# Modulated transformer layer with iterative attention and a block-quantised feed-forward product

A Trainium2 kernel in raw Bass, and a series of changes to it. Each change is traced through the code, then its result is given.

The rows are handled as 16 groups of 512 in a software pipeline: peeled steps -3 to 0, a loop of three iterations of four steps each, and peeled steps 13 to 15. The sync engine loads and stores, Pool adds and scales rows, ACT normalises and splits operands, PE transposes and multiplies, and DVE quantises and adds the residual. Each step has four slots, and the attention over the first 16 rows of each batch element is threaded through them: `before` parts at step 0, `attend` in the loop, `after` parts in the last steps. That attention shares the PSUM regions `ba` and `bb` between its products. Counted semaphores order everything between the engines.

## The inputs

The reference program's inputs, by name, type and shape:

~~~text
L0_attn_x: float32 [8, 1024, 512]
L0_attn_Wq: float32 [512, 512]
L0_attn_bq: float32 [512]
L0_attn_Wk: float32 [512, 512]
L0_attn_Wv: float32 [512, 512]
L0_attn_bv: float32 [512]
L0_attn_Wo: float32 [512, 512]
L0_attn_bo: float32 [512]
L0_attn_lna_w: float32 [512]
L0_attn_lnc_w: float32 [32]
L0_attn_lnd_w: float32 [32]
L0_attn_Wlq: float32 [32, 32]
L0_attn_blq: float32 [32]
L0_attn_Wlk: float32 [32, 32]
L0_attn_blk: float32 [32]
L0_attn_Wlv: float32 [32, 32]
L0_attn_blv: float32 [32]
L0_attn_temp: float32 []
L0_attn_threshold: float32 []
L0_attn_factor: float32 []
L0_ffn_weight: float32 [512, 512]
L0_ffn_bias: float32 [512]
L0_c: float32 [8, 512]
L0_wmod: float32 [512, 3072]
~~~

## The kernel

This version passes the check below. Parts that the changes do not touch are left out, as marked.

~~~python
from contextlib import ExitStack
import concourse.bass as bass
from concourse import mybir
F32 = mybir.dt.float32
F32R = mybir.dt.float32r
BF16 = mybir.dt.bfloat16
FP8 = mybir.dt.float8e4
ALU = mybir.AluOpType
ACT = mybir.ActivationFunctionType
AX = mybir.AxisListType.X
B, T, D = 8, 1024, 512
HEADS, HD, E, ITERS = 16, 32, 16, 3
P = 128
NC = D // P
TILES = 4
GROUPS = B * T // (P * TILES)
QB = 32
NB = D // QB
EPS = 1e-5
HALF = 2
V, C, SB, GB, GBIAS, CA, SA, GA = range(8)
def build(nc, x, xh, WqT, WkT, WvT, WoT, bo, lna, BDs, rows, columns, masks, w, bias, cT, wmod, ident, out):
    mod_dram = nc.dram_tensor("mod_scratch", (B, 8, D), F32, kind="Internal").ap()
    gbT_dram = nc.dram_tensor("gbT_scratch", (B, P, 8), F32, kind="Internal").ap()
    xg = x.rearrange("b (g p j) d -> (b g) p j d", p=P, j=TILES)
    og = out.rearrange("b (g p j) d -> (b g) p j d", p=P, j=TILES)
    with ExitStack() as ctx:
        def sb(name, shape, dt=F32):
            return ctx.enter_context(nc.sbuf_tensor(name, shape, dt))
        def sem(name):
            return ctx.enter_context(nc.semaphore(name))
        XIN = sb("XIN", [P, TILES, D])
        X1 = sb("X1", [P, 4, TILES, D])
        U = sb("U", [P, 2, TILES, D])
        OUT = sb("OUT", [P, 2, TILES, D])
        Q8 = sb("Q8", [P, 2, HALF, D], FP8)
        XH = sb("XH", [P, 2, NC, D], F32R)
        XL = sb("XL", [P, 2, NC, D], F32R)
        WH = sb("WH", [P, NC, D], F32R)
        WL = sb("WL", [P, NC, D], F32R)
        YT = sb("YT", [P, NC, D])
# ... lines 42 to 63 left out
        SH = sb("SH", [P, NC, P], F32R)
        SL = sb("SL", [P, NC, P], F32R)
        mv = sb("mv", [P, 2])
        col = sb("col", [P, 24])
        LNC, LND, BLK, BLV, BQ, BV, TEMP, THR, FAC, GM = 0, 1, 2, 3, 4, 8, 12, 13, 14, 16
        aux = sb("aux", [P, 8])
        BD = sb("BD", [P, 4, P])
# ... lines 71 to 90 left out
        MODS = list(mod_w)
# ... lines 92 to 99 left out
        ps = ctx.enter_context(nc.psum_tensor("ps", [P, 8, D], F32))
        XT_BANK, OT_BANK, YN_BANK = 0, 2, 4
# ... lines 102 to 140 left out
        class Step:
            def __init__(self, i, off, peeled):
                self.i, self.off, self.peeled = i, off, peeled
            def has(self, k):
                return not self.peeled or 0 <= self.off + k < GROUPS
            def group(self, k=0):
                return 4 * self.i + (self.off + k)
            def count(self, n, k, m):
                return 4 * n * self.i + (n * (self.off + k) + m)
            def batch(self, k):
                return 2 * self.i + (self.off + k) // 2
            def uses(self, k, slots):
                return (4 // slots) * self.i + (self.off + k) // slots
            def arrived(self, k):
                return 16 * self.i + 16 * ((self.off + k) // 4 + 1)
            def round(self, n=1, m=1):
                return n * self.i + m
            def place(self, o):
                return 4 * (self.off - 1) + o if not self.peeled else None
            def stores(self, k):
                return 32 * self.i + 16 * ((self.off + k) // 2)
            def slot(self, k, n):
                return (self.off + k) % n
            def parity(self, k):
                return (self.off + k) // 2 % 2
        def steps(eng, step):
            for t in range(-3, 1):
                step(Step(0, t, True))
            with eng.Fori(0, ITERS) as i:
                for r in range(4):
                    step(Step(i, 1 + r, False))
            for t in range(GROUPS - 3, GROUPS):
                step(Step(0, t, True))
        @block.sync
        def _(sp):
            def mod_row(buf, b, which, signal):
                sp.dma_start(buf, mod_dram[bass.ds(b, 1), which, :].to_broadcast([P, D])
                             ).then_inc(signal, 16)
            def load_gb(buf, b, signal):
                sp.dma_start(buf, gbT_dram[bass.ds(b, 1)].rearrange("a p n -> (a p) n")
                             ).then_inc(signal, 16)
            def chunked(a):
                return a.rearrange("(k p) n -> p k n", p=P)
            def load_mod(i):
                n = MODS[i]
                sp.dma_start(mod_w[n], chunked(wmod[:, n * D:(n + 1) * D])).then_inc(wmod_in[i], 16)
            sp.dma_start(cTs[:], cT.rearrange("(k p) b -> p k b", p=P)).then_inc(c_loaded, 16)
            load_mod(0)
            sp.dma_start(borow, bo[None, :].to_broadcast([B, D])).then_inc(vec_in, 16)
            sp.dma_start(birow, bias[None, :].to_broadcast([B, D])).then_inc(vec_in, 16)
            sp.dma_start(idf[:], ident).then_inc(small_in, 16)
            sp.dma_start(Wf, w.rearrange("(c p) k -> p c k", p=P)).then_inc(w_in, 16)
            sp.dma_start(XIN[:], xg[0]).then_inc(x_loaded, 16)
            load_mod(1)
            sp.dma_start(xs[:], xh).then_inc(head_in, 16)
            sp.dma_start(col[:, 0:20], columns).then_inc(head_in, 16)
            sp.dma_start(BD[:], BDs).then_inc(head_in, 16)
            sp.dma_start(lrow[:], rows).then_inc(head_in, 16)
            sp.dma_start(mk[:], masks).then_inc(head_in, 16)
            sp.wait_ge(v_row_done, 1)
            sp.dma_start(mod_dram[:, V, :], mrow[V]).then_inc(v_row_out, 16)
            load_mod(2)
            sp.wait_ge(v_row_out, 16)
            for b in range(2):
                mod_row(v_bc[:, b, :], b, V, v_in[b])
            sp.dma_start(X1[:, 1, :, :], xg[1]).then_inc(x_loaded_1, 16)
            load_mod(3)
            load_mod(4)
            def vector_loads():
                sp.wait_ge(cs_rows_done, 1)
                sp.dma_start(mod_dram[:, C:SB + 1, :], early[0:B, C:SB + 1, :]).then_inc(cs_rows_out, 16)
                sp.wait_ge(cs_rows_out, 16)
                for b in range(2):
                    mod_row(c_bc[:, b, :], b, C, c_in[b])
                    mod_row(sb_bc[:, b, :], b, SB, sb_in[b])
                load_mod(5)
                sp.dma_start(row_bc[:], lna[None, :].to_broadcast([P, D])).then_inc(lna_in, 16)
                sp.wait_ge(mod_mm, 6)
                sp.dma_start(Wb[:], chunked(WqT)).then_inc(wq_in, 16)
            def late_vectors():
                sp.wait_ge(gb_cp, 1)
                sp.dma_start(gbT_dram.rearrange("b p n -> p b n"), gbTs).then_inc(gbT_out, 16)
                sp.wait_ge(rows2_done, 1)
                sp.dma_start(mod_dram[:, GB, :], mrow[GB]).then_inc(scratch2_out, 16)
                sp.dma_start(mod_dram[:, GBIAS:GA + 1, :], late[0:B, :, :]).then_inc(scratch2_out, 16)
                sp.wait_ge(gbT_out, 16)
                load_gb(gbT[:, 0, :], 0, gb_in[0])
                sp.wait_ge(scratch2_out, 32)
                for b in range(B):
                    sp.dma_start(msp[E * b:E * b + E, 0:2, :], mod_dram[b:b + 1, CA:CA + 2, :].to_broadcast([E, 2, D])
                                 ).then_inc(msp_in, 16)
                sp.dma_start(Wk, chunked(WkT)).then_inc(wk_in, 16)
            def step(s):
                if s.off == GROUPS - 3:
                    sp.wait_ge(v_mm, 1)
                    sp.dma_start(Wb[:], chunked(WoT)).then_inc(wo_in, 16)
                    sp.dma_start(row_bc[:], bo[None, :].to_broadcast([P, D])).then_inc(bo_in, 16)
                    for b in range(B):
                        sp.dma_start(msp[E * b:E * b + E, 0:1, :], mod_dram[b:b + 1, GA:GA + 1, :].to_broadcast([E, 1, D])
                                     ).then_inc(msp2_in, 16)
                        sp.dma_start(msp[E * b:E * b + E, 1:5, :], mod_dram[b:b + 1, 1:5, :].to_broadcast([E, 4, D])
                                     ).then_inc(msp2_in, 16)
                if s.has(3) and not (s.peeled and s.off < -1):
                    sp.wait_ge(x1_done, s.count(2, 1 if s.peeled and s.off == -1 else 2, 2))
                    sp.dma_start(XIN[:], xg[bass.ds(s.group(3), 1)].rearrange("a p j d -> (a p) j d")
                                 ).then_inc(x_loaded, 16)
                if s.off % 2 == 1 and s.off >= 1:
                    if s.has(3):
                        bp = s.parity(3)
                        sp.wait_ge(x1_done, s.count(2, 0, 2))
                        mod_row(v_bc[:, bp, :], s.batch(3), V, v_in[bp])
                        sp.wait_ge(u_done, s.count(2, 0, 2))
                        mod_row(c_bc[:, bp, :], s.batch(3), C, c_in[bp])
                        sp.wait_ge(h_done, s.count(2, 0, 2))
                        mod_row(sb_bc[:, bp, :], s.batch(3), SB, sb_in[bp])
                    if s.has(1):
                        sp.wait_ge(yt_done, s.count(4, -1, 4))
                        load_gb(gbT[:, s.parity(1), :], s.batch(1), gb_in[s.parity(1)])
                if s.has(-1):
                    sp.wait_ge(o_done, s.count(4, -1, 4))
                    sp.dma_start(og[bass.ds(s.group(-1), 1)].rearrange("a p j d -> (a p) j d"),
                                 OUT[:, s.slot(-1, 2), :, :]).then_inc(stored[s.slot(-1, 2)], 16)
                if s.peeled and s.off == -3:
                    vector_loads()
                if s.peeled and s.off == -1:
                    late_vectors()
                if s.peeled and s.off == 0:
                    sp.wait_ge(q_mm, 1)
                    sp.dma_start(Wb[:], chunked(WvT)).then_inc(wv_in, 16)
            steps(sp, step)
            sp.wait_ge(o_done, 4 * GROUPS)
            sp.dma_start(og[GROUPS - 1], OUT[:, (GROUPS - 1) % 2, :, :]).then_inc(stored[(GROUPS - 1) % 2], 16)
            for slot in range(2):
                sp.wait_ge(stored[slot], 16 * GROUPS // 2)
            sp.wait_ge(head_out, 1)
            for b in range(B):
                sp.dma_start(out[b, 0:E, :], xs[E * b:E * b + E, :]).then_inc(head_stored, 16)
            sp.wait_ge(head_stored, 16 * B)
        @block.gpsimd
        def _(pool):
            nc.gpsimd.memset(ones[:], 1.0).then_inc(cleared, 1)
            nc.gpsimd.memset(eps[:], EPS).then_inc(zeroed, 1)
            nc.gpsimd.memset(prev[:], 0.0).then_inc(zeroed, 1)
            nc.gpsimd.memset(att[:], 0.0).then_inc(zeroed, 1)
            nc.gpsimd.memset(tsc[:, 5, 1:ITERS], 1.0).then_inc(zeroed, 1)
            nc.gpsimd.memset(tsc[:, 5, 0:1], 0.0).then_inc(zeroed, 1)
            def spread(a):
                return a.unsqueeze(1).to_broadcast([P, HALF, D])
            def halves(s, k):
                return [U[:, s.slot(k, 2), HALF * h:HALF * (h + 1), :] for h in range(2)]
            def scale_rows(s, k):
                bp = s.parity(k)
                pool.wait_ge(c_in[bp], s.arrived(k))
                for h, v in enumerate(halves(s, k)):
                    pool.wait_ge(z_done, s.count(4, k, HALF * (h + 1)))
                    nc.gpsimd.tensor_tensor(v, v, spread(c_bc[:, bp, :]), ALU.mult).then_inc(u_done, 1)
            def shift_rows(s, k):
                bp = s.parity(k)
                pool.wait_ge(sb_in[bp], s.arrived(k))
                for h, v in enumerate(halves(s, k)):
                    pool.wait_ge(u_done, s.count(2, k, h + 1))
                    nc.gpsimd.tensor_tensor(v, v, spread(sb_bc[:, bp, :]), ALU.add).then_inc(h_done, 1)
            def add_attn_bias(s, k):
                bp = s.parity(k)
                pool.wait_ge(v_in[bp], s.arrived(k))
                if s.peeled and s.off + k == 1:
                    pool.wait_ge(x_loaded_1, 16)
                else:
                    pool.wait_ge(x_loaded, 16 if s.peeled and s.off + k == 0 else s.count(16, k, 0))
                if not s.peeled or s.off + k >= 4:
                    pool.wait_ge(o_done, s.count(4, k - 4, 4))
                x_in = X1[:, 1, :, :] if s.peeled and s.off + k == 1 else XIN
                for h in range(2):
                    j = slice(HALF * h, HALF * (h + 1))
                    nc.gpsimd.tensor_tensor(X1[:, s.slot(k, 4), j, :], x_in[:, j, :], spread(v_bc[:, bp, :]),
                                            ALU.add).then_inc(x1_done, 1)
            def step(s):
                if s.has(3):
                    add_attn_bias(s, 3)
                if s.has(2):
                    scale_rows(s, 2)
                    shift_rows(s, 2)
            steps(pool, step)
        @block.scalar
        def _(act):
            A = nc.scalar
            act.wait_ge(c_loaded, 16)
            A.activation(cE[:], cTs[:], ACT.Exp, scale=-1.0).then_inc(exp_c, 1)
            def copy_mod(i):
                act.wait_ge(mod_mm, i + 1)
                A.copy(mods[MODS[i]], ps[0:B, i % 2, :]).then_inc(mod_cp, 1)
            for i in range(3):
                copy_mod(i)
            def chunked(bank):
                return bank.rearrange("p (c r) -> p c r", c=NC)
            def norm_std(n):
                act.wait_ge(var_done, n + 1)
                A.activation(st[:, 1, n:n + 1], st[:, 0, n:n + 1], ACT.Sqrt).then_inc(std_done, 1)
            def high_parts(s, k, c):
                if c == 0 and (not s.peeled or s.off + k >= 2):
                    act.wait_ge(ot_done, s.count(4, k - 2, 4))
                act.wait_ge(xt_done, s.count(4, k, c + 1))
                A.activation(XH[:, s.slot(k, 2), c, :], ps[:, XT_BANK + c % 2, :],
                             ACT.Identity).then_inc(xh_done, 1)
            def normalise(s, k):
                sl = s.slot(k, 2)
# ... lines 347 to 352 left out
            def sums(s, k, h):
                act.wait_ge(x1_done, s.count(2, k, h + 1))
                for j in range(HALF * h, HALF * (h + 1)):
                    A.activation(unused[:, j, :], X1[:, s.slot(k, 4), j, :], ACT.Identity,
                                 accum_out=total[:, j:j + 1]).then_inc(sum_done, 1)
            def deviations(s, k, h):
                sl = s.slot(k, 2)
                if h == 0:
                    act.wait_ge(sum_done, s.count(4, k, 4))
                    A.activation(negm[:, sl, :], total[:], ACT.Identity, scale=-1.0 / D).then_inc(mean_done, 1)
                    act.wait_ge(mean_done, s.count(1, k, 1))
                for j in range(HALF * h, HALF * (h + 1)):
                    A.activation(unused[:, j, :], X1[:, s.slot(k, 4), j, :], ACT.Square, bias=negm[:, sl, j:j + 1],
                                 accum_out=ss[:, j:j + 1]).then_inc(ss_done, 1)
                if h == 1:
                    act.wait_ge(ss_done, s.count(4, k, 4))
                    A.activation(sd[:, sl, :], ss[:], ACT.Sqrt, scale=1.0 / D, bias=eps[:]).then_inc(sd_done, 1)
            def scale_output(s, o):
                bp = s.parity(0)
# ... lines 372 to 378 left out
            def attend(s, n):
                if n == 0:
                    act.wait_ge(qc_mm, s.round())
                    A.activation(qc, chunked(ba), ACT.Identity, bias=aux[:, 0:1]).then_inc(qc_cp, 1)
                    A.activation(sq[:, 0, :], ba, ACT.Square, bias=aux[:, 0:1]).then_inc(qc_cp, 1)
                    act.wait_ge(kc_mm, s.round())
                    A.activation(sq[:, 1, :], bb, ACT.Square).then_inc(kc_sq, 1)
                elif n == 2:
                    act.wait_ge(lvar_done, s.round())
                    A.activation(st[:, 2, :], st[:, 1, :], ACT.Sqrt).then_inc(lstd_done, 1)
                elif n == 3:
                    act.wait_ge(knT_mm, s.round())
                    A.activation(knT, chunked(bb), ACT.Identity, scale=aux[:, 1:2]).then_inc(knT_cp, 1)
                    act.wait_ge(vn_mm, s.round())
                    A.copy(vn, ba).then_inc(vn_cp, 1)
                elif n == 4:
                    act.wait_ge(kv_mm, s.round(2, 1))
                    A.activation(kT, chunked(ba), ACT.Identity, bias=col[:, BLK:BLK + 1]).then_inc(kT_ready, 1)
                    act.wait_ge(kv_mm, s.round(2, 2))
                    A.activation(vT, chunked(bb), ACT.Identity, bias=col[:, BLV:BLV + 1]).then_inc(vT_ready, 1)
                elif n == 10:
                    act.wait_ge(sub_done, s.round())
                    A.activation(ex, lg, ACT.Exp).then_inc(ex_done, 1)
            def before(n):
                if n == 0:
                    act.wait_ge(hT_mm, 1)
                    A.copy(hT, chunked(ba)).then_inc(hT_cp, 1)
                elif n == 2:
                    act.wait_ge(k_mm, 1)
                    A.activation(kT, chunked(ba), ACT.Identity, scale=float(HD) ** -0.25).then_inc(kT_ready, 1)
                elif n == 3:
                    act.wait_ge(v_mm, 1)
                    for c in range(NC):
                        a = A.activation(vT[:, c, :], bb[:, c * P:(c + 1) * P], ACT.Identity,
                                         bias=col[:, BV + c:BV + c + 1])
                    a.then_inc(vT_ready, 1)
            def after(n):
                if n == 0:
                    act.wait_ge(attT_mm, 1)
                    A.copy(hT, chunked(ba)).then_inc(attT_cp, 1)
                elif n == 3:
                    norm_std(2)
                elif n == 4:
                    act.wait_ge(sxT_mm, 1)
                    A.activation(SH[:], chunked(ba), ACT.Identity).then_inc(sxh_cp, 1)
            def step(s):
                if s.has(2):
                    normalise(s, 2)
                if s.peeled and s.off == -2:
                    for k in range(NC):
                        act.wait_ge(wt_mm, k + 1)
                        A.activation(WH[:, k, :], ps[:, 2 + k, :], ACT.Identity).then_inc(wt_high, 1)
                    for i in range(3, 6):
                        copy_mod(i)
                for o in range(NC):
                    if s.has(0):
                        scale_output(s, o)
                    if s.has(1) and o in (1, 2):
                        high_parts(s, 1, 2 * o - 2)
                        high_parts(s, 1, 2 * o - 1)
                    if s.has(3) and o == 3:
                        deviations(s, 3, 1)
                    if s.has(0):
                        if not s.peeled:
                            attend(s, s.place(o))
                        elif s.off == 0:
                            before(o)
                        else:
                            after(4 * (s.off - (GROUPS - 3)) + o)
                    if s.has(3) and o < 2:
                        sums(s, 3, o)
                    elif s.has(3) and o == 2:
                        deviations(s, 3, 0)
                if s.peeled and s.off == -1:
                    act.wait_ge(t_ok, 1)
                    A.activation(tsc[:, 4, :], tsc[:, 3, :], ACT.Sqrt).then_inc(t_sqrt, 1)
                    norm_std(0)
                    norm_std(1)
            steps(act, step)
        @block.tensor
        def _(pe):
            M, TR = nc.tensor.matmul, nc.tensor.transpose
            def modulation(i):
                pe.wait_ge(wmod_in[i], 16)
                if i >= 2:
                    pe.wait_ge(mod_cp, i - 1)
                for k in range(NC):
                    m = M(ps[0:B, i % 2, :], cE[:, k, :], mod_w[MODS[i]][:, k, :], start=k == 0, stop=k == NC - 1)
                m.then_inc(mod_mm, 1)
            def turn(dst, src, signal):
                for k in range(NC):
                    m = TR(dst[:, k * P:(k + 1) * P], src[:, k * P:(k + 1) * P], idf[:])
                m.then_inc(signal, 1)
# ... lines 472 to 476 left out
            for k in range(NC):
                for c in range(NC):
                    m = TR(ps[:, 2 + k, c * P:(c + 1) * P], Wf[:, c, k * P:(k + 1) * P], idf[:])
                m.then_inc(wt_mm, 1)
            for i in range(3, 6):
                modulation(i)
# ... lines 483 to 488 left out
            pe.wait_ge(rows_ok, 2)
            M(ba[:, 0:1], lrow[0:1, 0, :], ones[0:1, 0:1], start=True, stop=True).then_inc(blq_mm, 1)
            def transposes(s, k, c):
                if not s.peeled or s.off + k > 0 or c >= 2:
                    pe.wait_ge(xh_done, s.count(4, k, c - 1))
                    pe.wait_ge(xl_done, s.count(4, k, c - 1))
                else:
                    pe.wait_ge(mod_cp, 6)
                for j in range(TILES):
                    if c == 0 and j % HALF == 0:
                        pe.wait_ge(xd_done, s.count(2, k, j // HALF + 1))
                    m = TR(ps[:, XT_BANK + c % 2, j * P:(j + 1) * P], U[:, s.slot(k, 2), j, c * P:(c + 1) * P], idf[:])
                m.then_inc(xt_done, 1)
            def product(s, o):
# ... lines 503 to 509 left out
                for k in range(NC):
                    if o == 0:
                        pe.wait_ge(xh_done, s.count(4, 0, k + 1))
                    M(bank, WH[:, k, oc], XH[:, sl, k, :], start=k == 0, stop=False)
                    M(bank, WL[:, k, oc], XH[:, sl, k, :], start=False, stop=False)
                for k in range(NC):
                    if o == 0:
                        pe.wait_ge(xl_done, s.count(4, 0, k + 1))
                    m = M(bank, WH[:, k, oc], XL[:, sl, k, :], start=False, stop=k == NC - 1)
                m.then_inc(ot_done, 1)
            def back(s, k, o):
                pe.wait_ge(yt_done, s.count(4, k, o + 1))
                if not s.peeled or s.off + k > 0 or o >= 2:
                    pe.wait_ge(o_done, s.count(4, k, o - 1))
                for j in range(TILES):
                    m = TR(ps[:, YN_BANK + o % 2, j * P:(j + 1) * P], YT[:, o, j * P:(j + 1) * P], idf[:])
                m.then_inc(yn_done, 1)
            def project(bank, state, dg, row, signal):
                for c in range(NC):
                    r = slice(c * P, (c + 1) * P)
                    M(bank[:, r], ones[0:1, :], lrow[0:1, row, :], start=True, stop=False)
                    m = M(bank[:, r], state[:, c, :], BD[:, dg, :], start=False, stop=True)
                m.then_inc(signal, 1)
            def attend(s, n):
                if n == 0:
                    pe.wait_ge(q_ready, s.round())
                    M(ba, BD[:, 0, :], qT, start=True, stop=True).then_inc(qc_mm, 1)
                    pe.wait_ge(kT_ready, s.round())
                    pe.wait_ge(stop_done, s.round())
                    pe.wait_ge(vT_ready, s.round())
                    project(bb, kT, 2, 1, kc_mm)
                elif n == 1:
                    pe.wait_ge(qc_cp, s.round(2, 2))
                    for c in range(NC):
                        m = M(ba[:, 4 * c:4 * c + 4], sq[:, 0, c * P:(c + 1) * P], col[:, GM:GM + 4],
                              start=True, stop=True)
                    m.then_inc(vq_mm, 1)
                elif n == 3:
                    pe.wait_ge(kn_done, s.round())
                    turn(bb, kn, knT_mm)
                    pe.wait_ge(vT_ready, s.round())
                    project(ba, vT, 3, 2, vn_mm)
                elif n == 4:
                    pe.wait_ge(vn_cp, s.round())
                    M(ba, BD[:, 1, :], kT, start=True, stop=True).then_inc(kv_mm, 1)
                    M(bb, BD[:, 3, :], vT, start=True, stop=True).then_inc(kv_mm, 1)
                elif 5 <= n <= 8:
                    q = n - 5
                    if q == 0:
                        pe.wait_ge(vT_ready, s.round(1, 2))
                        M(ba, mk[:, 0:P], mk[:, P:P + D], start=True, stop=False, skip_group_check=True)
                    pe.wait_ge(cleared, 1)
                    for c in range(NC):
                        for j in range(4):
                            r = slice(32 * j, 32 * j + 32)
                            x0 = (q * NC + c) * 32
                            m = M(ba[r, x0:x0 + 32], qc[32 * q:32 * q + 32, c, r], knT[32 * q:32 * q + 32, c, r],
                                  start=False, stop=True, skip_group_check=True)
                    m.then_inc(lg_mm, 1)
                elif n == 11:
                    pe.wait_ge(cleared, 1)
                    pe.wait_ge(eT_done, s.round())
                    for h in range(HEADS):
                        for j in range(4):
                            r = slice(32 * j, 32 * j + 32)
                            m = M(bb[r, 32 * h:32 * h + 32], eT[r, h % 4, h // 4, :], vn[r, 32 * h:32 * h + 32],
                                  start=True, stop=True)
                    m.then_inc(pv_mm, 1)
                elif n == 13:
                    pe.wait_ge(ai_done, s.round())
                    turn(ba, cur, aiT_mm)
                    pe.wait_ge(dsum_done, s.round())
                    M(bb[:, 0:1], ones[:], dn[:, 0:1], start=True, stop=True).then_inc(dsum_mm, 1)
            def qkv(bank, weight, signal, loaded):
# ... lines 584 to 588 left out
                m.then_inc(signal, 1)
            def before(n):
                if n == 0:
                    pe.wait_ge(hs_done, 1)
                    turn(ba, hs, hT_mm)
                elif n == 1:
                    pe.wait_ge(hT_cp, 1)
                    pe.wait_ge(gb_cp, 1)
                    qkv(bb, Wb, q_mm, wq_in)
                elif n == 2:
                    qkv(ba, Wk, k_mm, wk_in)
                elif n == 3:
                    pe.wait_ge(q_ready, 1)
                    qkv(bb, Wb, v_mm, wv_in)
            def after(n):
                if n == 0:
                    pe.wait_ge(stop_done, ITERS + 1)
                    turn(ba, att, attT_mm)
                elif n == 1:
                    pe.wait_ge(attT_cp, 1)
                    pe.wait_ge(wo_in, 16)
                    for k in range(NC):
                        m = M(bb, hT[:, k, :], Wb[:, k, :], start=k == 0, stop=k == NC - 1)
                    m.then_inc(proj_mm, 1)
                elif n == 4:
                    pe.wait_ge(sxd_done, 1)
                    turn(ba, hs, sxT_mm)
                elif n == 5:
                    pe.wait_ge(sxl_done, 1)
                    for k in range(NC):
                        M(bb, SH[:, k, :], WH[:, k, :], start=k == 0, stop=False)
                        M(bb, SH[:, k, :], WL[:, k, :], start=False, stop=False)
                        m = M(bb, SL[:, k, :], WH[:, k, :], start=False, stop=k == NC - 1)
                    m.then_inc(sy_mm, 1)
            def step(s):
                for o in range(NC):
                    if not s.peeled and 6 <= s.place(o) <= 8:
                        pe.wait_ge(lg_mm, s.round(4, s.place(o) - 5))
                    if s.has(0):
                        product(s, o)
                    if s.has(0) and o > 0:
                        back(s, 0, o - 1)
                    if s.has(0):
                        if not s.peeled:
                            attend(s, s.place(o))
                        elif s.off == 0:
                            before(o)
                        else:
                            after(4 * (s.off - (GROUPS - 3)) + o)
                    if s.has(1) and o in (1, 2):
                        transposes(s, 1, 2 * o - 2)
                        transposes(s, 1, 2 * o - 1)
                if s.has(0):
                    back(s, 0, 3)
            steps(pe, step)
        @block.vector
        def _(dve):
            W_ = nc.vector
            TT, TS, STT, RED, REC = (W_.tensor_tensor, W_.tensor_scalar, W_.scalar_tensor_tensor,
                                     W_.tensor_reduce, W_.reciprocal)
            chain = [0]
            def link(ins):
                ins.then_inc(dve_step, 1)
                chain[0] += 1
                dve.wait_ge(dve_step, chain[0])
# ... lines 654 to 666 left out
            def temperatures():
# ... lines 668 to 674 left out
                link(TT(t0, t0, ok, ALU.mult))
                TT(t1, t0, no, ALU.add).then_inc(t_ok, 1)
                dve.wait_ge(t_sqrt, 1)
                link(REC(rs, rs))
                link(TT(rs, rs, ok, ALU.mult))
# ... lines 680 to 696 left out
            W_.tensor_copy(mrow[SB], mods[3]).then_inc(cs_rows_done, 1)
            dve.wait_ge(head_in, 16 * 5)
            for n, i in enumerate((0, 2)):
                link(RED(bdm[:, n:n + 1], BD[:, i, :], AX, ALU.add))
# ... lines 701 to 704 left out
            for i in range(2):
                link(RED(lsm[:, i:i + 1], lrow[:, i, 0:HD], AX, ALU.add))
                link(TS(lsm[:, i:i + 1], lsm[:, i:i + 1], 1.0 / HD, None, ALU.mult))
                TS(lrow[:, i, :], lrow[:, i, :], lsm[:, i:i + 1], None, ALU.subtract).then_inc(rows_ok, 1)
            link(TS(aux[:, 1:2], col[:, LNC:LNC + 1], col[:, LND:LND + 1], float(HD) ** -0.5, ALU.mult, ALU.mult))
            link(TS(col[:, BQ:BQ + 4], col[:, BQ:BQ + 4], float(HD) ** -0.25, None, ALU.mult))
            link(W_.memset(dn[:, 6:7], 0.0))
            link(W_.memset(dn[:, 7:8], 1.0))
            def constants():
                for k in range(NC):
                    dve.wait_ge(wt_high, k + 1)
                    TT(WL[:, k, :], ps[:, 2 + k, :], WH[:, k, :].bitcast(F32), ALU.subtract).then_inc(wt_low, 1)
                dve.wait_ge(mod_cp, 4)
                gate(mods[5], GB, birow, GBIAS, rows_done)
# ... lines 719 to 725 left out
            def norm(dst, src, n):
# ... lines 727 to 731 left out
                link(TS(dst, src, mv[:, 0:1], st[:, 3, n:n + 1], ALU.subtract, ALU.mult))
            def head_input():
                temperatures()
                dve.wait_ge(zeroed, 5)
                dve.wait_ge(blq_mm, 1)
                link(W_.tensor_copy(aux[:, 0:1], ba[:, 0:1]))
                dve.wait_ge(msp_in, 16 * B)
                dve.wait_ge(lna_in, 16)
                norm(hs[:], xs[:], 0)
                link(TT(hs[:], hs[:], msp[:, 0, :], ALU.mult))
                link(TT(hs[:], hs[:], msp[:, 1, :], ALU.add))
                norm(hs[:], hs[:], 1)
                TT(hs[:], hs[:], row_bc[:], ALU.mult).then_inc(hs_done, 1)
            def heads(a):
                return a.rearrange("p (h d) -> p h d", d=HD)
            def wide16(a):
                return a.unsqueeze(2).to_broadcast([P, HEADS, HD])
            def chunked(bank):
                return bank.rearrange("p (c r) -> p c r", c=NC)
            def before(n):
                if n == 1:
                    dve.wait_ge(q_mm, 1)
                    STT(qT, chunked(bb), float(HD) ** -0.25,
                        col[:, BQ:BQ + 4].unsqueeze(2).to_broadcast([P, NC, P]),
                        ALU.mult, ALU.add).then_inc(q_ready, 1)
                elif n == 3:
                    W_.memset(dn[:, 1:2], 0.0).then_inc(stop_done, 1)
            def attend(s, n):
# ... lines 760 to 808 left out
                elif n == 14:
# ... lines 810 to 817 left out
                    dve.wait_ge(dn_step, s.round(5, 3))
                    TT(dn[:, 5:6], dn[:, 4:5], tsc[:, 5, bass.ds(s.i, 1)], ALU.mult).then_inc(dn_step, 1)
                    dve.wait_ge(dn_step, s.round(5, 4))
                    TT(dn[:, 6:7], dn[:, 6:7], dn[:, 5:6], ALU.max).then_inc(dn_step, 1)
                    dve.wait_ge(dn_step, s.round(5, 5))
                    TS(dn[:, 7:8], dn[:, 6:7], -1.0, 1.0, ALU.mult, ALU.add).then_inc(stop_done, 1)
            def after(n):
                if n == 1:
                    dve.wait_ge(proj_mm, 1)
                    dve.wait_ge(bo_in, 16)
                    dve.wait_ge(msp2_in, 2 * 16 * B)
                    link(TT(hs[:], bb, row_bc[:], ALU.add))
                    link(TT(hs[:], hs[:], msp[:, 0, :], ALU.mult))
                    link(TT(xs[:], xs[:], hs[:], ALU.add))
                elif n == 2:
                    norm(hs[:], xs[:], 2)
                    link(TT(hs[:], hs[:], msp[:, 1, :], ALU.mult))
                    link(TT(hs[:], hs[:], msp[:, 2, :], ALU.add))
                elif n == 3:
                    quantise(hs[:].unsqueeze(1), 0, NB).then_inc(sxd_done, 1)
                    link(TT(xs[:], xs[:], msp[:, 4, :], ALU.add))
                elif n == 4:
                    dve.wait_ge(sxh_cp, 1)
                    TT(SL[:], chunked(ba), SH[:].bitcast(F32), ALU.subtract).then_inc(sxl_done, 1)
                elif n == 5:
                    dve.wait_ge(sy_mm, 1)
                    link(TT(hs[:], bb, msp[:, 3, :], ALU.mult))
                    TT(xs[:], xs[:], hs[:], ALU.add).then_inc(head_out, 1)
            def low_parts(s, k, c):
                if c == 0 and (not s.peeled or s.off + k >= 2):
# ... lines 848 to 857 left out
            def quantised(s, k, part):
                u = [U[:, s.slot(k, 2), HALF * h:HALF * (h + 1), :].rearrange("p j (n k) -> p (j n) k", k=QB)
                     for h in range(2)]
                q = [Q8[:, h].rearrange("p j (n k) -> p (j n) k", k=QB) for h in range(2)]
                wide = lambda a, h: a[:, h, :].unsqueeze(2).to_broadcast([P, HALF * NB, QB])
                if part == 0:
                    for h in range(2):
                        dve.wait_ge(h_done, s.count(2, k, h + 1))
                        RED(amax[:, h, :], u[h], AX, ALU.max, apply_absolute_value=True).then_inc(am_done, 1)
                    for h in range(2):
                        dve.wait_ge(am_done, s.count(2, k, h + 1))
                        TS(s64[:, h, :], amax[:, h, :], 64.0 / 7.5, 64e-30, ALU.mult, ALU.max).then_inc(s_done, 1)
                    for h in range(2):
                        dve.wait_ge(s_done, s.count(2, k, h + 1))
                        REC(inv[:, h, :], s64[:, h, :]).then_inc(iv_done, 1)
                if part == 1:
                    for h in range(2):
                        dve.wait_ge(gb_mm, 1)
                        dve.wait_ge(iv_done, s.count(2, k, h + 1))
                        TT(q[h], u[h], wide(inv, h), ALU.mult, saturate=False).then_inc(q_done, 1)
                    for h in range(2):
                        dve.wait_ge(gb_mm, 1)
                        dve.wait_ge(q_done, s.count(2, k, h + 1))
                        TT(u[h], q[h], wide(s64, h), ALU.mult).then_inc(xd_done, 1)
            def add_chunk(s, k, o):
                c = slice(o * P, (o + 1) * P)
                if o == 0 and (not s.peeled or s.off + k >= 2):
                    dve.wait_ge(stored[s.slot(k, 2)], s.stores(k))
                dve.wait_ge(yn_done, s.count(4, k, o + 1))
                TT(OUT[:, s.slot(k, 2), :, c], ps[:, YN_BANK + o % 2, :].rearrange("p (j c) -> p j c", j=TILES),
                   X1[:, s.slot(k, 4), :, c], ALU.add).then_inc(o_done, 1)
            def slot(s, o):
                if not s.has(0):
                    return
                if not s.peeled:
                    attend(s, s.place(o))
                elif s.off == 0:
                    before(o)
                else:
                    after(4 * (s.off - (GROUPS - 3)) + o)
            def step(s):
                if s.has(1):
                    quantised(s, 1, 0)
                if s.has(-1):
                    add_chunk(s, -1, 2)
                    add_chunk(s, -1, 3)
                if s.has(2):
                    scales(s, 2)
                if s.peeled and s.off == -2:
                    constants()
                if s.has(1):
                    quantised(s, 1, 1)
                slot(s, 0)
                for o in range(2):
                    if s.has(1):
                        low_parts(s, 1, 2 * o)
                        low_parts(s, 1, 2 * o + 1)
                    if s.has(0):
                        add_chunk(s, 0, o)
                    slot(s, o + 1)
                slot(s, 3)
                if s.peeled and s.off == -1:
                    head_input()
            steps(dve, step)
            add_chunk(Step(0, GROUPS - 1, True), 0, 2)
            add_chunk(Step(0, GROUPS - 1, True), 0, 3)
def kernel(L0_attn_x, L0_attn_Wq, L0_attn_bq, L0_attn_Wk, L0_attn_Wv, L0_attn_bv, L0_attn_Wo, L0_attn_bo,
           L0_attn_lna_w, L0_attn_lnc_w, L0_attn_lnd_w, L0_attn_Wlq, L0_attn_blq, L0_attn_Wlk, L0_attn_blk,
           L0_attn_Wlv, L0_attn_blv, L0_attn_temp, L0_attn_threshold, L0_attn_factor, L0_ffn_weight,
           L0_ffn_bias, L0_c, L0_wmod):
    import numpy as np
    import concourse.bacc as bacc
    from concourse.bass_utils import run_bass_kernel_spmd
    t = lambda a: np.ascontiguousarray(np.asarray(a).T)
    chunks = lambda a: np.asarray(a).reshape(NC, P).T
    four = lambda a: np.tile(np.asarray(a), 4)[:, None]
    down = lambda a: np.full((P, 1), np.asarray(a), np.float32)
    r = np.arange(P)
# ... lines 936 to 943 left out
    arrays = {
        "x": np.asarray(L0_attn_x), "xh": np.ascontiguousarray(np.asarray(L0_attn_x)[:, :E]).reshape(P, D),
        "WqT": t(L0_attn_Wq), "WkT": t(L0_attn_Wk), "WvT": t(L0_attn_Wv), "WoT": t(L0_attn_Wo),
        "bo": np.asarray(L0_attn_bo), "lna": np.asarray(L0_attn_lna_w), "BDs": diagonals,
        "rows": np.stack([np.tile(np.asarray(a), 4) for a in (L0_attn_blq, L0_attn_blk, L0_attn_blv)])[None],
        "columns": np.ascontiguousarray(np.concatenate(
            [four(L0_attn_lnc_w), four(L0_attn_lnd_w), four(L0_attn_blk), four(L0_attn_blv),
             chunks(L0_attn_bq), chunks(L0_attn_bv), down(L0_attn_temp), down(L0_attn_threshold),
# ... lines 952 to 957 left out
    args = {n: nc.dram_tensor("in_" + n, a.shape, mybir.dt.from_np(a.dtype), kind="ExternalInput").ap()
            for n, a in arrays.items()}
    o = nc.dram_tensor("out", (B, T, D), F32, kind="ExternalOutput").ap()
# ... lines 961 to 964 left out
~~~

## The check

Each version is built for the chip and then run in the instruction-level simulator with its race detector on. The run must end, and the outputs must be finite and agree with the reference within bounds. A version can fail by a data race (a PSUM bank conflict among them), a semaphore race, a deadlock, NaN or inf, wrong values, a read of memory that it has not written, or a refusal by the build. The simulator fills memory that was never written with NaN and refuses most reads of bytes that still belong to an earlier tile.

## Change 1, to the kernel above

This one passes the check and is taken as given; a later change starts from it.

~~~diff
--- before.py
+++ after.py
@@ -18,6 +18,8 @@
 NB = D // QB
 EPS = 1e-5
 HALF = 2
+BEFORE = ((), (), (), (0, 1, 2, 3))
+AFTER = {0: (0,), 1: (1,), 7: (2, 3), 8: (4,), 9: (5,)}
 V, C, SB, GB, GBIAS, CA, SA, GA = range(8)
 def build(nc, x, xh, WqT, WkT, WvT, WoT, bo, lna, BDs, rows, columns, masks, w, bias, cT, wmod, ident, out):
     mod_dram = nc.dram_tensor("mod_scratch", (B, 8, D), F32, kind="Internal").ap()
@@ -215,9 +217,9 @@
                     mod_row(sb_bc[:, b, :], b, SB, sb_in[b])
                 load_mod(5)
                 sp.dma_start(row_bc[:], lna[None, :].to_broadcast([P, D])).then_inc(lna_in, 16)
+            def late_vectors():
                 sp.wait_ge(mod_mm, 6)
                 sp.dma_start(Wb[:], chunked(WqT)).then_inc(wq_in, 16)
-            def late_vectors():
                 sp.wait_ge(gb_cp, 1)
                 sp.dma_start(gbT_dram.rearrange("b p n -> p b n"), gbTs).then_inc(gbT_out, 16)
                 sp.wait_ge(rows2_done, 1)
@@ -309,6 +311,8 @@
                     pool.wait_ge(x_loaded, 16 if s.peeled and s.off + k == 0 else s.count(16, k, 0))
                 if not s.peeled or s.off + k >= 4:
                     pool.wait_ge(o_done, s.count(4, k - 4, 4))
+                if s.peeled and s.off + k == 2:
+                    pool.wait_ge(mod_mm, 4)
                 x_in = X1[:, 1, :, :] if s.peeled and s.off + k == 1 else XIN
                 for h in range(2):
                     j = slice(HALF * h, HALF * (h + 1))
@@ -438,22 +442,24 @@
                         high_parts(s, 1, 2 * o - 1)
                     if s.has(3) and o == 3:
                         deviations(s, 3, 1)
+                    if s.peeled and s.off == 0 and o == 3:
+                        act.wait_ge(t_ok, 1)
+                        A.activation(tsc[:, 4, :], tsc[:, 3, :], ACT.Sqrt).then_inc(t_sqrt, 1)
+                        norm_std(0)
+                        norm_std(1)
                     if s.has(0):
                         if not s.peeled:
                             attend(s, s.place(o))
                         elif s.off == 0:
-                            before(o)
+                            for n in BEFORE[o]:
+                                before(n)
                         else:
-                            after(4 * (s.off - (GROUPS - 3)) + o)
+                            for n in AFTER.get(4 * (s.off - (GROUPS - 3)) + o, ()):
+                                after(n)
                     if s.has(3) and o < 2:
                         sums(s, 3, o)
                     elif s.has(3) and o == 2:
                         deviations(s, 3, 0)
-                if s.peeled and s.off == -1:
-                    act.wait_ge(t_ok, 1)
-                    A.activation(tsc[:, 4, :], tsc[:, 3, :], ACT.Sqrt).then_inc(t_sqrt, 1)
-                    norm_std(0)
-                    norm_std(1)
             steps(act, step)
         @block.tensor
         def _(pe):
@@ -533,8 +539,8 @@
             def attend(s, n):
                 if n == 0:
                     pe.wait_ge(q_ready, s.round())
+                    pe.wait_ge(kT_ready, s.round())
                     M(ba, BD[:, 0, :], qT, start=True, stop=True).then_inc(qc_mm, 1)
-                    pe.wait_ge(kT_ready, s.round())
                     pe.wait_ge(stop_done, s.round())
                     pe.wait_ge(vT_ready, s.round())
                     project(bb, kT, 2, 1, kc_mm)
@@ -632,9 +638,11 @@
                         if not s.peeled:
                             attend(s, s.place(o))
                         elif s.off == 0:
-                            before(o)
+                            for n in BEFORE[o]:
+                                before(n)
                         else:
-                            after(4 * (s.off - (GROUPS - 3)) + o)
+                            for n in AFTER.get(4 * (s.off - (GROUPS - 3)) + o, ()):
+                                after(n)
                     if s.has(1) and o in (1, 2):
                         transposes(s, 1, 2 * o - 2)
                         transposes(s, 1, 2 * o - 1)
@@ -892,9 +900,11 @@
                 if not s.peeled:
                     attend(s, s.place(o))
                 elif s.off == 0:
-                    before(o)
+                    for n in BEFORE[o]:
+                        before(n)
                 else:
-                    after(4 * (s.off - (GROUPS - 3)) + o)
+                    for n in AFTER.get(4 * (s.off - (GROUPS - 3)) + o, ()):
+                        after(n)
             def step(s):
                 if s.has(1):
                     quantised(s, 1, 0)
@@ -915,9 +925,9 @@
                     if s.has(0):
                         add_chunk(s, 0, o)
                     slot(s, o + 1)
+                if s.peeled and s.off == 0:
+                    head_input()
                 slot(s, 3)
-                if s.peeled and s.off == -1:
-                    head_input()
             steps(dve, step)
             add_chunk(Step(0, GROUPS - 1, True), 0, 2)
             add_chunk(Step(0, GROUPS - 1, True), 0, 3)
~~~

## Change 2, on top of change 1

~~~diff
--- before.py
+++ after.py
@@ -18,7 +18,7 @@
 NB = D // QB
 EPS = 1e-5
 HALF = 2
-BEFORE = ((), (), (), (0, 1, 2, 3))
+BEFORE = ((), (0,), (1,), (2, 3))
 AFTER = {0: (0,), 1: (1,), 7: (2, 3), 8: (4,), 9: (5,)}
 V, C, SB, GB, GBIAS, CA, SA, GA = range(8)
 def build(nc, x, xh, WqT, WkT, WvT, WoT, bo, lna, BDs, rows, columns, masks, w, bias, cT, wmod, ident, out):
@@ -442,11 +442,6 @@
                         high_parts(s, 1, 2 * o - 1)
                     if s.has(3) and o == 3:
                         deviations(s, 3, 1)
-                    if s.peeled and s.off == 0 and o == 3:
-                        act.wait_ge(t_ok, 1)
-                        A.activation(tsc[:, 4, :], tsc[:, 3, :], ACT.Sqrt).then_inc(t_sqrt, 1)
-                        norm_std(0)
-                        norm_std(1)
                     if s.has(0):
                         if not s.peeled:
                             attend(s, s.place(o))
@@ -460,6 +455,11 @@
                         sums(s, 3, o)
                     elif s.has(3) and o == 2:
                         deviations(s, 3, 0)
+                if s.peeled and s.off == -1:
+                    act.wait_ge(t_ok, 1)
+                    A.activation(tsc[:, 4, :], tsc[:, 3, :], ACT.Sqrt).then_inc(t_sqrt, 1)
+                    norm_std(0)
+                    norm_std(1)
             steps(act, step)
         @block.tensor
         def _(pe):
@@ -925,9 +925,9 @@
                     if s.has(0):
                         add_chunk(s, 0, o)
                     slot(s, o + 1)
-                if s.peeled and s.off == 0:
+                slot(s, 3)
+                if s.peeled and s.off == -1:
                     head_input()
-                slot(s, 3)
             steps(dve, step)
             add_chunk(Step(0, GROUPS - 1, True), 0, 2)
             add_chunk(Step(0, GROUPS - 1, True), 0, 3)
~~~

The change returns head_input and ACT's square roots for it to the end of step -1, and spreads the before parts over the last three slots of step 0. Two things are to be checked: whether the msp_in and lna_in loads that head_input awaits can finish before DVE enters step 0, and whether DVE's wait for q_mm in slot 2 needs nothing that DVE issues later.

`lna_in` is raised by the `row_bc` load in `vector_loads`, at the sync engine's step -3. `msp_in` comes from eight loads of 16 in `late_vectors` at step -1, against `dve.wait_ge(msp_in, 16 * B)`, 128. Ahead of them stand `x1_done` 2, Pool's group 0, and `mod_mm` 6, from `modulation(5)` before PE's steps, whose weights `vector_loads` fetched. The gate rows are formed by `constants` in DVE's step -2. ACT's square roots close its step -1. None of this needs DVE's step 0, so `head_input` completes first.

PE issues part 1, which raises `q_mm`, in slot 2 ahead of `transposes(s, 1, 2)`. Before that it needs `hs_done`, raised at step -1, then `xh_done` and `xl_done` 3 and 4, which belong to group 0, and `xd_done` 3 and 4, from `quantised(s, 1, 1)` early in DVE's step 0. `hT_cp` comes from ACT's slot 1, after `xt_done` 5 and 6 of PE's slot 1. For group 0, `back` of chunks 0 and 1 awaits no `o_done`. DVE's share is all issued before `slot(s, 2)`, so `q_mm` arrives.

Verdict: it passes the check.

Result: the version passed the check.

## Change 3, on top of change 2

~~~diff
--- before.py
+++ after.py
@@ -18,7 +18,7 @@
 NB = D // QB
 EPS = 1e-5
 HALF = 2
-BEFORE = ((), (0,), (1,), (2, 3))
+BEFORE = ((), (), (), (0, 1, 2, 3))
 AFTER = {0: (0,), 1: (1,), 7: (2, 3), 8: (4,), 9: (5,)}
 V, C, SB, GB, GBIAS, CA, SA, GA = range(8)
 def build(nc, x, xh, WqT, WkT, WvT, WoT, bo, lna, BDs, rows, columns, masks, w, bias, cT, wmod, ident, out):
@@ -446,18 +446,21 @@
                         if not s.peeled:
                             attend(s, s.place(o))
                         elif s.off == 0:
-                            for n in BEFORE[o]:
-                                before(n)
+                            before(o)
                         else:
-                            for n in AFTER.get(4 * (s.off - (GROUPS - 3)) + o, ()):
-                                after(n)
+                            after(4 * (s.off - (GROUPS - 3)) + o)
                     if s.has(3) and o < 2:
                         sums(s, 3, o)
                     elif s.has(3) and o == 2:
                         deviations(s, 3, 0)
-                if s.peeled and s.off == -1:
+                if s.peeled and s.off == -3:
+                    for k in range(NC):
+                        act.wait_ge(wt_mm, k + 1)
+                        A.activation(WH[:, k, :], ps[:, 2 + k, :], ACT.Identity).then_inc(wt_high, 1)
+                if s.peeled and s.off == -2:
                     act.wait_ge(t_ok, 1)
                     A.activation(tsc[:, 4, :], tsc[:, 3, :], ACT.Sqrt).then_inc(t_sqrt, 1)
+                if s.peeled and s.off == -1:
                     norm_std(0)
                     norm_std(1)
             steps(act, step)
@@ -925,9 +928,9 @@
                     if s.has(0):
                         add_chunk(s, 0, o)
                     slot(s, o + 1)
+                if s.peeled and s.off == 0:
+                    head_input()
                 slot(s, 3)
-                if s.peeled and s.off == -1:
-                    head_input()
             steps(dve, step)
             add_chunk(Step(0, GROUPS - 1, True), 0, 2)
             add_chunk(Step(0, GROUPS - 1, True), 0, 3)
~~~

The change puts head_input and PE's and DVE's before parts at the end of step 0, returns ACT to one part per slot, adds WH copies at step -3 and splits ACT's square roots over two steps. Two things are to be checked: whether t_ok can arrive while ACT waits at step -2, and whether ACT's slot 0 wait for hT_mm can be met before scale_output continues.

`t_ok` is raised in `temperatures`, called by `head_input`, now in DVE's step 0 behind `add_chunk(s, 0, 0)` and its `yn_done` 1. That count needs `product(s, 0)`, which awaits `xh_done` 1 to 4 from ACT's `high_parts` at step -1, behind the `t_ok` wait. So `t_ok` cannot arrive. In slot 0 of step 0 ACT awaits `hT_mm`, while PE's part 0 sits in slot 3 behind `transposes(s, 1, 2)`, which needs `xh_done` 5 from ACT's slot 1. Both places are circles.

An earlier fault comes first. The added loop at step -3 writes `WH[:, k, :]` from `ps[:, 2 + k, :]` after `act.wait_ge(wt_mm, k + 1)`. The loop at step -2 is still there and writes the same four chunks behind the same wait. `wt_mm` counts PE's transposes, and the first copies signal `wt_high`, which the second loop does not await. The two writes of `WH[:, 0, :]` are thus unordered for the race detector, ahead of the `t_ok` wait that ends step -2. Both carry equal values, so this pair alone would not harm a chip. The check meets a data race.

Verdict: it fails with a data race.

Result: the version failed with a data race.

~~~text
RaceCondition: Single-core race (core 0)
WRITE(WH) without proper synchronization with prior op WRITE(WH) which is Activation instruction #15, but this WRITE is only synchronized with Activation instructions through #14.
Prior Instruction I-510 : ACT Activation wait:S[wt_mm]>=1 out=[dt.float32r@WH_set:[[2048, 128], [1, 512]]] in=[dt.float32@ps_set+1024:[[4096, 128], [1, 512]], 0, 1, 0] func=ActivationFunctionType.Identity  update:S[wt_high]++1
Current Instruction I-523 : ACT Activation wait:S[wt_mm]>=1 out=[dt.float32r@WH_set:[[2048, 128], [1, 512]]] in=[dt.float32@ps_set+1024:[[4096, 128], [1, 512]], 0, 1, 0] func=ActivationFunctionType.Identity  update:S[wt_high]++1
~~~

## Change 4, on top of change 2

~~~diff
--- before.py
+++ after.py
@@ -211,15 +211,19 @@
             def vector_loads():
                 sp.wait_ge(cs_rows_done, 1)
                 sp.dma_start(mod_dram[:, C:SB + 1, :], early[0:B, C:SB + 1, :]).then_inc(cs_rows_out, 16)
+                sp.dma_start(xs[:], xh).then_inc(head_in, 16)
+                sp.dma_start(col[:, 0:20], columns).then_inc(head_in, 16)
+                sp.dma_start(BD[:], BDs).then_inc(head_in, 16)
                 sp.wait_ge(cs_rows_out, 16)
                 for b in range(2):
                     mod_row(c_bc[:, b, :], b, C, c_in[b])
                     mod_row(sb_bc[:, b, :], b, SB, sb_in[b])
-                load_mod(5)
+                sp.dma_start(lrow[:], rows).then_inc(head_in, 16)
+                sp.dma_start(mk[:], masks).then_inc(head_in, 16)
                 sp.dma_start(row_bc[:], lna[None, :].to_broadcast([P, D])).then_inc(lna_in, 16)
-            def late_vectors():
                 sp.wait_ge(mod_mm, 6)
                 sp.dma_start(Wb[:], chunked(WqT)).then_inc(wq_in, 16)
+            def late_vectors():
                 sp.wait_ge(gb_cp, 1)
                 sp.dma_start(gbT_dram.rearrange("b p n -> p b n"), gbTs).then_inc(gbT_out, 16)
                 sp.wait_ge(rows2_done, 1)
~~~

The change adds loads of xs, col, BD, lrow and mk to vector_loads beside the opening ones, takes load_mod(5) out, and moves the WqT load back there from late_vectors. Two things are to be checked: whether the added loads of col and lrow are ordered against DVE's in-place updates of them, and whether wmod_in[5] is still raised for modulation, so that mod_mm reaches 6.

The added loads follow `sp.wait_ge(cs_rows_done, 1)`, which DVE raises on `W_.tensor_copy(mrow[SB], mods[3])`. Only after that instruction does DVE execute `dve.wait_ge(head_in, 16 * 5)` and then update `lrow[:, i, :]` and `col[:, BQ:BQ + 4]` in place. No wait in `vector_loads` places the loads behind those updates, so the first place fails.

It fails first on the semaphore. The five opening loads bring `head_in` to 80, and the added `xs` load takes it to 96, ordered after `cs_rows_done` but not after DVE's wait. Four opening loads plus this one also make 80. The Trainium skill's page "DMA: Bandwidth & Descriptors" says that a later transfer's increments can fill the count when two in flight share a semaphore. For the race detector, DVE's wait could then pass without one opening load's increment. This is a semaphore race.

`load_mod(5)` is also gone, and the opening issues only 0 to 4. `modulation(5)` would wait for `wmod_in[5]`, `mod_mm` would stop at 5, and `sp.wait_ge(mod_mm, 6)` would hold. That wait stands behind the added loads, so the race is met first.

Verdict: it fails with a semaphore race.

Result: the version failed with a semaphore race.

~~~text
SemaphoreRace: SP (I-76) increments semaphore 148:head_in from 80 to 96 and is not ordered after DVE (I-2326)'s wait for it >= 80, which can be met by SP (I-63) (incremented it to 64), SP (I-64) (incremented it to 80) and also by SP (I-64) (incremented it to 80) and this update: on hardware the wait may pass after either.
~~~
